# Hypergraph convolution and routed expert feed-forward layer over a batch of graphs

A Trainium2 kernel in raw Bass, and a series of changes to it. Each change is traced through the code, then its result is given.

The kernel is a software pipeline over N graphs. Each call of `body` runs the hypergraph convolution of graph g (`conv`), the feed-forward part of graph f = g − 1 (`ffn`) and the loading and normalising of graph g + 1 (`prep`), and `steps` peels the first body and the last two from the loop. SP moves data, the tensor engine multiplies and transposes into eight PSUM banks that several stages share, ScalarE and the vector engine evacuate the banks as high and low parts, and GpSimd computes statistics and residual sums. The on-chip buffers, among them `outb`, `x1k`, `x2` and the four `silu` slots, are reused from one graph to the next. Order between engines comes from hand-placed semaphores; most grow by a fixed amount per graph, which `wait(eng, s, g, per, k)` turns into a wait for g · per + k.

## The inputs

The reference program's inputs, by name, type and shape:

~~~text
x: float32 [16, 512, 256]
adj: float32 [16, 512, 512]
L0_gnn_W1: float32 [512, 256]
L0_gnn_b1: float32 [512]
L0_gnn_gamma: float32 [512]
L0_gnn_beta: float32 [512]
L0_gnn_W2: float32 [256, 512]
L0_gnn_b2: float32 [256]
L0_ffn_router_w: float32 [256, 4]
L0_ffn_router_b: float32 [4]
L0_ffn_expert_w: float32 [4, 256, 256]
L0_ffn_expert_b: float32 [4, 256]
L0_ffn_out_w: float32 [256, 256]
L0_ffn_out_b: float32 [256]
L0_ffn_norm_w: float32 [256]
~~~

## The kernel

This version passes the check below. Parts that the changes do not touch are left out, as marked.

~~~python
from contextlib import ExitStack
import concourse.bass as bass
from concourse import mybir
ALU = mybir.AluOpType
ACT = mybir.ActivationFunctionType
F32 = mybir.dt.float32
F16 = mybir.dt.float16
BF16 = mybir.dt.bfloat16
I32 = mybir.dt.int32
X = mybir.AxisListType.X
RMAX = bass.bass_isa.ReduceOp.max
P = 128
EPS_LN = 1e-5
EPS_RMS = 1e-6
XS = 2.0 ** 11
A2S = 2.0 ** -9
HS = 2.0 ** 10
WS = 2.0 ** 13
VS = 2.0 ** -19
def build(nc, x, adj, wrow, w1t, b1, gamma, beta, w2t, b2, rw, rb, ew, eb, ow, ob, nw, out):
    N, C, D = x.shape
    DH = w1t.shape[1]
    NE = ew.shape[1]
    CT, KD, KH = C // P, D // P, DH // P
    CG = 2
    assert (C, D, DH, NE) == (512, 256, 512, 4)
    with ExitStack() as ctx:
        def sb(name, shape, dt):
            return ctx.enter_context(nc.sbuf_tensor(name, shape, dt))
        def sem(name):
            return ctx.enter_context(nc.semaphore(name))
        bank = [ctx.enter_context(nc.psum_tensor(f"bank{i}", [P, 512], F32)) for i in range(8)]
        HT_BANK, A1_BANK, D_BANK, A2_BANK = (0, 2, 3, 1), (0, 2), 4, (3, 1)
        A3_BANK, HNT_BANK, V_BANK, U_BANK, B3_BANK = (0, 2, 3, 1), (4, 0, 4, 0), (1, 2), (3, 4), (1, 4)
        XT_BANK, R_BANK, E_BANK, CT_BANK, O_BANK = (5, 6), 7, (5, 6, 7, 5, 6, 7, 5, 6), (7, 5), (6, 7)
# ... lines 36 to 119 left out
        w_in, c_pool, c_dve, c_act, c_pe = (sem(n) for n in ("w_in", "c_pool", "c_dve", "c_act", "c_pe"))
        x_in, adj_in, out_st = sem("x_in"), sem("adj_in"), sem("out_st")
        ht_rdy, a3_rdy, hnt_rdy = sem("ht_rdy"), sem("a3_rdy"), sem("hnt_rdy")
        a1_rdy, a2_rdy, v_rdy, u_rdy, b3_rdy = (sem(n) for n in ("a1_rdy", "a2_rdy", "v_rdy", "u_rdy", "b3_rdy"))
# ... lines 124 to 129 left out
        xs_hi, th_dn = sem("xs_hi"), sem("th_dn")
        silu_dn = sem("silu_dn")
        h_made, be_max, be_dn, xs_lo, xstat, lg_dn, arg_dn, mask_dn = (
            sem(n) for n in ("h_made", "be_max", "be_dn", "xs_lo", "xstat", "lg_dn", "arg_dn", "mask_dn"))
# ... lines 134 to 137 left out
        ystat = sem("ystat")
        a2_lo, v_lo, xt_lo, ct_lo, y_dn = (sem(n) for n in ("a2_lo", "v_lo", "xt_lo", "ct_lo", "y_dn"))
        comb_st = sem("comb_st")
        xrs_st, yrs_st = sem("xrs_st"), sem("yrs_st")
        hrs_st = sem("hrs_st")
        rr_st = sem("rr_st")
        xb_st = sem("xb_st")
        w_cur, x1_kept, x2o_dn = sem("w_cur"), sem("x1_kept"), sem("x2o_dn")
        out_rdy = sem("out_rdy")
        def wait(eng, s, g, per, k):
            v = g * per + k
            if not isinstance(v, int) or v > 0:
                eng.wait_ge(s, v)
        def steps(eng, body, prep):
            body(eng, 0, True, False, True)
            with eng.Fori(1, N - 1) as g:
                body(eng, g, True, True, True)
            body(eng, N - 1, True, True, False)
            body(eng, N, False, True, False)
        block = ctx.enter_context(nc.Block())
        NW = 16 * 16
        @block.sync
        def _(sp):
            sp.dma_start(xin[:, :, :], x[0].rearrange("(t p) d -> p t d", p=P)).then_inc(x_in, 16)
            sp.dma_start(adjin[:, :, :], adj[0].rearrange("(t p) e -> p t e", p=P)).then_inc(adj_in, 16)
            for dst, src in (
                (w2f[:, :, :], w2t.rearrange("(k p) f -> p k f", p=P)),
                (gam[:, :], gamma), (bet[:, :], beta),
                (w1f[:, :, :], w1t.rearrange("(k p) h -> p k h", p=P)),
                (ewf[:, :, :].rearrange("p k (e h) -> p k e h", e=NE), ew.rearrange("(k p) e h -> p k e h", p=P)),
                (owf[:, :, :], ow.rearrange("(k p) h -> p k h", p=P)),
                (rwf[:, :, :], rw.rearrange("(k p) e -> p k e", p=P)),
                (ebrow[:, :], eb), (wf[:, :, :], wrow),
                (b1b[:, :], b1.to_broadcast([P, DH])),
                (b2b[:, 0, :], b2.to_broadcast([P, D])), (obb[:, 0, :], ob.to_broadcast([P, D])),
                (nwb[:, :], nw.to_broadcast([P, D])), (rbb[:, 0, :], rb.to_broadcast([P, NE])),
            ):
                sp.dma_start(dst, src).then_inc(w_in, 16)
            def body(sp, g, conv, ffn, prep):
                if prep:
                    wait(sp, h_made, g, 1, 1)
                    sp.dma_start(adjin[:, :, :], adj[g + 1].rearrange("(t p) e -> p t e", p=P)).then_inc(adj_in, 16)
                    wait(sp, xb_st, g, 2, 2)
                    sp.dma_start(xin[:, :, :], x[g + 1].rearrange("(t p) d -> p t d", p=P)).then_inc(x_in, 16)
                if ffn:
                    f = g - 1
                    for j in range(2):
                        wait(sp, out_rdy, f, 2, j + 1)
                        sp.dma_start(out[f].rearrange("(t p) d -> p t d", p=P)[:, CG * j:CG * j + CG, :],
                                     outb[:, CG * j:CG * j + CG, :]).then_inc(out_st, 16)
            steps(sp, body, None)
            sp.wait_ge(out_st, 32 * N)
        NWEIGHTS = 14
        @block.gpsimd
        def _(gp):
            tt = nc.gpsimd.tensor_tensor
            nc.gpsimd.memset(ident[:, :], 0.0).then_inc(c_pool, 1)
            nc.gpsimd.memset(ident16[:, :], 0.0).then_inc(c_pool, 1)
            nc.gpsimd.memset(tri[:, :, :, :], 1.0).then_inc(c_pool, 1)
            for t, v in ((epsln, EPS_LN), (epsrms, EPS_RMS), (mhalf, -0.5), (mone, -1.0), (invd, 1.0 / D)):
                nc.gpsimd.memset(t[:, :], v).then_inc(c_pool, 1)
            gp.wait_ge(c_pool, 8)
            for m in (ident, ident16):
                gp.affine_select(out=m[:, :], in_=m[:, :], compare_op=ALU.not_equal, fill=1.0, base=0,
                                 pattern=[[-1, P]], channel_multiplier=1).then_inc(c_pool, 1)
            gp.affine_select(out=tri[:, :, :, :], in_=tri[:, :, :, :], compare_op=ALU.is_gt, fill=0.0, base=0,
                             pattern=[[0, CT], [1, NE], [-1, NE]], channel_multiplier=0).then_inc(c_pool, 1)
            def root(stat, mv, ve, rs, nm, nb, sem_st, g, per, k, s, stat_per, stat_k):
                wait(gp, stat, g, stat_per, stat_k)
                tt(ve[:, s], mv[:, s, 1], epsln[:, s], ALU.add).then_inc(sem_st, 1)
                tt(nm[:, s], mv[:, s, 0], mone[:, s], ALU.mult).then_inc(sem_st, 1)
                wait(gp, sem_st, g, per, k + 2)
                tt(rs[:, s], ve[:, s], mhalf[:, s], ALU.pow).then_inc(sem_st, 1)
                wait(gp, sem_st, g, per, k + 3)
                tt(nb[:, s], nm[:, s], rs[:, s], ALU.mult).then_inc(sem_st, 1)
            ALL = slice(0, CT)
            def prep_x(g):
                wait(gp, d_rdy, g - 1, 1, 1)
                root(xstat, xmv, xve, xrs, xnm, xnb, xrs_st, g, 4, 0, ALL, 1, 1)
                nc.gpsimd.tensor_copy(wcur[:, :, :], wparts[:, g, :, :]).then_inc(w_cur, 1)
            def make_xb(g):
                wait(gp, xn_dn, g, 4, 4)
                wait(gp, x1_dn, g - 1, 4, 4)
                tt(xb[:, :, :], xin[:, :, :], xn[:, :, :], ALU.add).then_inc(xb_st, 1)
                wait(gp, xb_st, g, 2, 1)
                tt(xb[:, :, :], xb[:, :, :], b2b[:, :, :], ALU.add).then_inc(xb_st, 1)
            gp.wait_ge(c_dve, 1)
            nc.gpsimd.partition_all_reduce(pmax[:, :], mags[:, :], P, RMAX).then_inc(c_pool, 1)
            gp.wait_ge(c_dve, 2)
            prep_x(0)
            make_xb(0)
            def body(gp, g, conv, ffn, prep):
                f = g - 1
                if ffn:
                    wait(gp, x2_dn, f, 4, 4)
                    wait(gp, y_dn, f - 1, 2, 2)
                    wait(gp, out_rdy, f - 1, 2, 2)
                    tt(x2o[:, :, :], x2[:, :, :], obb[:, :, :], ALU.add).then_inc(x2o_dn, 1)
                    nc.gpsimd.tensor_copy(x1k[:, :, :], x1[:, :, :]).then_inc(x1_kept, 1)
                if prep:
                    prep_x(g + 1)
                if conv:
                    for t in range(CT):
                        root(hstat, hmv, hve, hrs, hnm, hnb, hrs_st, g, 16, 4 * t, slice(t, t + 1), 4, t + 1)
                if ffn:
                    wait(gp, sq_dn, f, 4, 4)
                    tt(yms[:, :], yss[:, :], invd[:, :], ALU.mult).then_inc(rr_st, 1)
                    wait(gp, rr_st, f, 3, 1)
                    tt(yme[:, :], yms[:, :], epsrms[:, :], ALU.add).then_inc(rr_st, 1)
                    wait(gp, rr_st, f, 3, 2)
                    tt(yrr[:, :], yme[:, :], mhalf[:, :], ALU.pow).then_inc(rr_st, 1)
                if conv:
                    root(ystat, ymv, yve, yrs, ynm, ynb, yrs_st, g, 4, 0, ALL, 1, 1)
                if ffn:
                    for j in range(2):
                        s = slice(CG * j, CG * j + CG)
                        wait(gp, yf_dn, f, 4, CG * j + CG)
                        if j == 0:
                            wait(gp, out_st, f - 1, 32, 32)
                        tt(outb[:, s, :], yf[:, s, :], x1k[:, s, :], ALU.add).then_inc(out_rdy, 1)
                if prep:
                    make_xb(g + 1)
            steps(gp, body, None)
        @block.scalar
        def _(act):
            af = nc.scalar.activation
            def prep_x(g):
                wait(act, xrs_st, g, 4, 4)
                wait(act, xb_st, g - 1, 2, 2)
                wait(act, xs_lo, g - 1, 1, 1)
                for t in range(CT):
                    af(xn[:, t, :], xin[:, t, :], ACT.Identity, bias=xnb[:, t:t + 1],
                       scale=xrs[:, t:t + 1]).then_inc(xn_dn, 1)
                wait(act, xn_dn, g, 4, 4)
                wait(act, a1_rdy, g - 1, 2, 2)
                af(xsh[:, :, :], xn[:, :, :], ACT.Copy, scale=XS).then_inc(xs_hi, 1)
            act.wait_ge(c_pool, 8)
            af(ysq[:, 0:1], epsln[:, 0:1], ACT.Silu).then_inc(c_act, 1)
            prep_x(0)
            act.wait_ge(c_dve, 3)
            for i, (full, hi) in enumerate(((w1f, w1h), (w2g, w2h), (ewf, ewh), (owf, owh), (rwf, rwh))):
                af(hi[:, :, :], full[:, :, :], ACT.Copy, scale=wsc[:, i:i + 1]).then_inc(c_act, 1)
            def hi_rows(dst, src, t, scale, s_hi):
                af(dst, src, ACT.Copy, scale=scale).then_inc(s_hi, 1)
            def expert(act, f, i):
                wait(act, e_rdy, f, 8, i + 1)
                if i < 4:
                    wait(act, comb_st, f - 1, 16, 16)
                else:
                    wait(act, comb_st, f, 16, 4 * ((i - 4) // 2) + 4)
                af(silu[:, i % 4, :], bank[E_BANK[i]][:, :], ACT.Silu, scale=ksc[:, 2:3]).then_inc(silu_dn, 1)
            def relu(act, g, t):
                wait(act, z_dn, g, 4, t + 1)
                af(r[:, t, :], z[:, t, :], ACT.Relu).then_inc(relu_dn, 1)
            def norm_h(act, g, t):
                wait(act, hrs_st, g, 16, 4 * t + 4)
                af(hn[:, t, :], r[:, t, :], ACT.Identity, bias=hnb[:, t:t + 1],
                   scale=hrs[:, t:t + 1]).then_inc(hn_dn, 1)
            def hnt_part(act, g, t):
                wait(act, hnt_rdy, g, 4, t + 1)
                af(hnth[:, t, :], bank[HNT_BANK[t]][:, :], ACT.Copy, scale=HS).then_inc(hnt_hi, 1)
            def v_part(act, g, j):
                wait(act, v_rdy, g, 2, j + 1)
                af(vh[:, CG * j:CG * j + CG, :], bank[V_BANK[j]][:, :].rearrange("p (t d) -> p t d", t=CG),
                   ACT.Copy, scale=VS).then_inc(v_hi, 1)
            def ct_part(act, f, j):
                wait(act, ct_rdy, f, 2, j + 1)
                af(cth[:, :, 256 * j:256 * j + 256], bank[CT_BANK[j]][:, :].rearrange("p (k c) -> p k c", k=KD),
                   ACT.Copy).then_inc(ct_hi, 1)
            def squares(act, f, j):
                wait(act, y_dn, f, 2, j + 1)
                if j == 0:
                    wait(act, rr_st, f - 1, 3, 3)
                for t in range(CG * j, CG * j + CG):
                    wait(act, sq_dn, f, 4, t)
                    af(ysq[:, :], y[:, t, :], ACT.Square, accum_out=yss[:, t:t + 1]).then_inc(sq_dn, 1)
            def body(act, g, conv, ffn, prep):
                f = g - 1
                if conv:
                    wait(act, be_max, g - 1, 1, 1)
                    for k in range(CT):
                        wait(act, ht_rdy, g, 4, k + 1)
                        af(ht16[:, k, :], bank[HT_BANK[k]][:, 0:256].bitcast(F16), ACT.Copy,
                           accum_out=deg[:, k:k + 1]).then_inc(ht_cp, 1)
                if ffn:
                    wait(act, yrs_st, f, 4, 4)
                    wait(act, x2o_dn, f - 1, 1, 1)
                    for t in range(CT):
                        af(x2[:, t, :], x1[:, t, :], ACT.Identity, bias=ynb[:, t:t + 1],
                           scale=yrs[:, t:t + 1]).then_inc(x2_dn, 1)
                if conv:
                    wait(act, be_dn, g, 1, 1)
                    for e in range(CT):
                        if e % CG == 0:
                            wait(act, a1_rdy, g, 2, e // CG + 1)
                        af(a1h[:, e, :], bank[A1_BANK[e // CG]][:, 256 * (e % CG):256 * (e % CG) + 256], ACT.Copy,
                           scale=be[:, e:e + 1]).then_inc(a1_hi, 1)
                if ffn:
                    for j in range(2):
                        wait(act, xt_rdy, f, 2, j + 1)
                        af(xth[:, :, 256 * j:256 * j + 256],
                           bank[XT_BANK[j]][:, :].rearrange("p (k c) -> p k c", k=KD),
                           ACT.Copy, scale=XS).then_inc(xt_hi, 1)
                if conv:
                    for k in range(KD):
                        wait(act, a2_rdy, g, 2, k + 1)
                        af(a2h[:, k, :], bank[A2_BANK[k]][:, :], ACT.Copy, scale=A2S).then_inc(a2_hi, 1)
                if ffn:
                    wait(act, arg_dn, f, 1, 1)
                    af(th[:, :, :], arg[:, :, :], ACT.Tanh).then_inc(th_dn, 1)
                    expert(act, f, 0)
                    expert(act, f, 1)
                if prep:
                    prep_x(g + 1)
                if conv:
                    relu(act, g, 0)
                    relu(act, g, 1)
                    relu(act, g, 2)
                    norm_h(act, g, 0)
                    relu(act, g, 3)
                    norm_h(act, g, 1)
                if ffn:
                    expert(act, f, 2)
                if conv:
                    norm_h(act, g, 2)
                if ffn:
                    expert(act, f, 3)
                if conv:
                    norm_h(act, g, 3)
                if ffn:
                    for i in range(4, 8):
                        expert(act, f, i)
                if conv:
                    hnt_part(act, g, 0)
                    hnt_part(act, g, 1)
                    hnt_part(act, g, 2)
                    v_part(act, g, 0)
                    hnt_part(act, g, 3)
                if ffn:
                    ct_part(act, f, 0)
                if conv:
                    v_part(act, g, 1)
                if ffn:
                    ct_part(act, f, 1)
                    squares(act, f, 0)
                if conv:
                    for e in range(CT):
                        if e % CG == 0:
                            wait(act, u_rdy, g, 2, e // CG + 1)
                        af(uh[:, e, :], bank[U_BANK[e // CG]][:, 256 * (e % CG):256 * (e % CG) + 256], ACT.Copy,
                           scale=be[:, e:e + 1]).then_inc(u_hi, 1)
                if ffn:
                    squares(act, f, 1)
            steps(act, body, None)
        @block.vector
        def _(dve):
            v = nc.vector
            TT, TS, STT = v.tensor_tensor, v.tensor_scalar, v.scalar_tensor_tensor
            own = sem("dve_setup")
            count = [0]
            def done(ins):
                count[0] += 1
                ins.then_inc(own, 1)
                dve.wait_ge(own, count[0])
            def prep_h(g):
                wait(dve, adj_in, g, 16, 16)
                wait(dve, u_rdy, g - 1, 2, 2)
                TS(h16[:, :, :], adjin[:, :, :], 0.0, None, ALU.not_equal).then_inc(h_made, 1)
            def prep_x_stats(g):
                wait(dve, x_in, g, 16, 16)
                for t in range(CT):
                    v.bn_stats(xbn[:, t, :], xin[:, t, :]).then_inc(xbn_dn, 1)
            def prep_x_aggr(g):
                wait(dve, xbn_dn, g, 4, 4)
                wait(dve, xrs_st, g - 1, 4, 4)
                v.memset(spare[:, :], 0.0)
                for t in range(CT):
                    ins = v.bn_aggr(xmv[:, t, :], xbn[:, t, :])
                ins.then_inc(xstat, 1)
            def prep_x_lo(g):
                wait(dve, xs_hi, g, 1, 1)
                STT(xsl[:, :, :], xn[:, :, :], XS, xsh[:, :, :], ALU.mult, ALU.subtract).then_inc(xs_lo, 1)
# ... lines 420 to 432 left out
            def magnitude(col, src, rows, n, scale):
                done(STT(absbuf[0:rows, 0:n], src, -1.0, src, ALU.mult, ALU.max))
                done(v.reduce_max(mags[0:rows, col:col + 1], absbuf[0:rows, 0:n], X))
                if scale != 1.0:
                    done(TS(mags[0:rows, col:col + 1], mags[0:rows, col:col + 1], scale, None, ALU.mult))
# ... lines 438 to 482 left out
            def combine(f, t):
                for e in range(NE):
                    src = silu[:, (2 * t + e // 2) % 4, D * (e % 2):D * (e % 2) + D]
                    m = mask[:, t, e:e + 1]
                    if e % 2 == 0:
                        wait(dve, silu_dn, f, 8, 2 * t + e // 2 + 1)
                    if e == 0:
                        TS(comb[:, t, :], src, m, None, ALU.mult).then_inc(comb_st, 1)
                    else:
                        wait(dve, comb_st, f, 16, 4 * t + e)
                        STT(comb[:, t, :], src, m, comb[:, t, :], ALU.mult, ALU.add).then_inc(comb_st, 1)
            def z_part(g, t):
                wait(dve, a3_rdy, g, 4, t + 1)
                STT(z[:, t, :], bank[A3_BANK[t]][:, :], dna[:, t:t + 1], b1b[:, :], ALU.mult, ALU.add).then_inc(z_dn, 1)
            def h_stats(g, t):
                wait(dve, relu_dn, g, 4, t + 1)
                v.bn_stats(hbn[:, t, :], r[:, t, :]).then_inc(hbn_dn, 1)
            def h_aggr(g, t):
                v.bn_aggr(hmv[:, t, :], hbn[:, t, :]).then_inc(hstat, 1)
            def hnt_part(g, t):
                wait(dve, hnt_hi, g, 4, t + 1)
                STT(hntl[:, t, :], bank[HNT_BANK[t]][:, :], HS, hnth[:, t, :], ALU.mult, ALU.subtract).then_inc(hnt_lo, 1)
            def v_part(g, j):
                wait(dve, v_hi, g, 2, j + 1)
                s = slice(CG * j, CG * j + CG)
                STT(vl[:, s, :], bank[V_BANK[j]][:, :].rearrange("p (t d) -> p t d", t=CG), VS, vh[:, s, :],
                    ALU.mult, ALU.subtract).then_inc(v_lo, 1)
            def ct_part(f, j):
                wait(dve, ct_hi, f, 2, j + 1)
                s = slice(256 * j, 256 * j + 256)
                TT(ctl[:, :, s], bank[CT_BANK[j]][:, :].rearrange("p (k c) -> p k c", k=KD), cth[:, :, s],
                   ALU.subtract).then_inc(ct_lo, 1)
            def y_part(f, j):
                wait(dve, o_rdy, f, 2, j + 1)
                if j == 0:
                    wait(dve, x2o_dn, f, 1, 1)
                s = slice(CG * j, CG * j + CG)
                STT(y[:, s, :], bank[O_BANK[j]][:, :].rearrange("p (t d) -> p t d", t=CG), ksc[:, 3:4], x2o[:, s, :],
                    ALU.mult, ALU.add).then_inc(y_dn, 1)
            def body(dve, g, conv, ffn, prep):
                f = g - 1
                if conv:
# ... lines 525 to 551 left out
                if conv:
                    for k in range(KD):
                        wait(dve, a2_hi, g, 2, k + 1)
                        STT(a2l[:, k, :], bank[A2_BANK[k]][:, :], A2S, a2h[:, k, :], ALU.mult,
                            ALU.subtract).then_inc(a2_lo, 1)
                if prep:
                    prep_x_stats(g + 1)
                if ffn:
# ... lines 560 to 563 left out
                    TT(ldf[:, :, :, :], lg[:, :, :].unsqueeze(2).to_broadcast([P, CT, NE, NE]),
                       lg[:, :, :].unsqueeze(3).to_broadcast([P, CT, NE, NE]), ALU.subtract).then_inc(r_step, 1)
                if prep:
                    prep_x_aggr(g + 1)
                if ffn:
# ... lines 569 to 587 left out
                    combine(f, 0)
                if prep:
                    prep_x_lo(g + 1)
                if conv:
# ... lines 592 to 635 left out
                if ffn:
                    y_part(f, 1)
                if prep:
                    prep_h(g + 1)
                if conv:
                    wait(dve, xb_st, g, 2, 2)
                    if ffn:
                        wait(dve, x1_kept, f, 1, 1)
                    for j in range(2):
                        wait(dve, b3_rdy, g, 2, j + 1)
                        for t in range(CG * j, CG * j + CG):
                            STT(x1[:, t, :], bank[B3_BANK[j]][:, 256 * (t % CG):256 * (t % CG) + 256],
                                dnb[:, t:t + 1], xb[:, t, :], ALU.mult, ALU.add).then_inc(x1_dn, 1)
                        for t in range(CG * j, CG * j + CG):
                            wait(dve, x1_dn, g, 4, t + 1)
                            v.bn_stats(ybn[:, t, :], x1[:, t, :]).then_inc(ybn_dn, 1)
                if ffn:
                    wait(dve, rr_st, f, 3, 3)
                    for t in range(CT):
                        if t == 1 and conv:
                            wait(dve, ybn_dn, g, 4, 4)
                        STT(yf[:, t, :], y[:, t, :], yrr[:, t:t + 1], nwb[:, :], ALU.mult, ALU.mult).then_inc(yf_dn, 1)
                        if t == 1 and conv:
                            for a in range(CT):
                                ins = v.bn_aggr(ymv[:, a, :], ybn[:, a, :])
                            ins.then_inc(ystat, 1)
                elif conv:
                    wait(dve, ybn_dn, g, 4, 4)
                    v.memset(spare[:, :], 0.0)
                    for a in range(CT):
                        ins = v.bn_aggr(ymv[:, a, :], ybn[:, a, :])
                    ins.then_inc(ystat, 1)
            steps(dve, body, None)
        @block.tensor
        def _(pe):
            mm = nc.tensor.matmul
            def three(outp, lh, ll, rh, rl, first, last):
                mm(outp, lh, rh, start=first, stop=False)
                mm(outp, lh, rl, start=False, stop=False)
                return mm(outp, ll, rh, start=False, stop=last)
            pe.wait_ge(w_in, 16 * NWEIGHTS)
            for k in range(KH):
                ins = mm(bank[0][0:1, 0:D], bet[:, k:k + 1], w2f[:, k, :], start=(k == 0), stop=(k == KH - 1))
            ins.then_inc(c_pe, 1)
            def experts(f, t):
                for p in range(2):
                    i = 2 * t + p
                    b = bank[E_BANK[i]][:, :]
                    if i == 2:
                        wait(pe, lg_dn, f, 1, 1)
                    if i >= 3:
                        wait(pe, silu_dn, f, 8, i - 2)
                    mm(b, ones[:, :], ebias[:, 512 * p:512 * p + 512], start=True, stop=False)
                    for k in range(KD):
                        ins = three(b, xth[:, k, P * t:P * t + P], xtl[:, k, P * t:P * t + P],
                                    ewh[:, k, 512 * p:512 * p + 512], ewl[:, k, 512 * p:512 * p + 512], False, k == KD - 1)
                    ins.then_inc(e_rdy, 1)
            def transposed_h(g, t):
                wait(pe, hn_dn, g, 4, t + 1)
                if t >= 2:
                    wait(pe, hnt_lo, g, 4, t - 1)
                for k in range(KH):
                    ins = nc.tensor.transpose(bank[HNT_BANK[t]][:, P * k:P * k + P], hn[:, t, P * k:P * k + P], ident[:, :])
                ins.then_inc(hnt_rdy, 1)
            def v_tile(g, t):
                wait(pe, hnt_lo, g, 4, t + 1)
                if t == 0:
                    wait(pe, z_dn, g, 4, 4)
                b = bank[V_BANK[t // CG]][:, D * (t % CG):D * (t % CG) + D]
                mm(b, ones[:, :], vbias[:, :], start=True, stop=False)
                for k in range(KH):
                    ins = three(b, hnth[:, t, P * k:P * k + P], hntl[:, t, P * k:P * k + P], w2h[:, k, :], w2l[:, k, :],
                                False, k == KH - 1)
                if t % CG == CG - 1:
                    ins.then_inc(v_rdy, 1)
            def transposed_comb(f, j):
                if j == 0:
                    wait(pe, silu_dn, f, 8, 6)
                wait(pe, comb_st, f, 16, 4 * (CG * j + CG))
                for k in range(KD):
                    for t in range(CG):
                        ins = nc.tensor.transpose(bank[CT_BANK[j]][:, 256 * k + P * t:256 * k + P * t + P],
                                                  comb[:, CG * j + t, P * k:P * k + P], ident[:, :])
                ins.then_inc(ct_rdy, 1)
            def out_product(f, j):
                wait(pe, ct_lo, f, 2, j + 1)
                for t in range(CG * j, CG * j + CG):
                    b = bank[O_BANK[j]][:, D * (t % CG):D * (t % CG) + D]
                    for k in range(KD):
                        ins = three(b, cth[:, k, P * t:P * t + P], ctl[:, k, P * t:P * t + P], owh[:, k, :], owl[:, k, :],
                                    k == 0, k == KD - 1)
                ins.then_inc(o_rdy, 1)
            def incidence(g, banks, weights, hi, lo, s_rdy):
                for e in range(CT):
                    b = bank[banks[e // CG]][:, D * (e % CG):D * (e % CG) + D]
                    for k in range(CT):
                        mm(b, weights[:, k, P * e:P * e + P], hi[:, k, :], start=(k == 0), stop=False)
                        ins = mm(b, weights[:, k, P * e:P * e + P], lo[:, k, :], start=False, stop=(k == CT - 1))
                    if e % CG == CG - 1:
                        ins.then_inc(s_rdy, 1)
            def body(pe, g, conv, ffn, prep):
                f = g - 1
                if conv:
                    wait(pe, h_made, g, 1, 1)
                    for k in range(CT):
                        s, per, n = ((hnt_lo, 4, 4), (v_lo, 2, 2), (u_lo, 4, 2), (x1_dn, 4, 2))[k]
                        wait(pe, s, g - 1, per, n)
                        for c in range(CT):
                            ins = nc.tensor.transpose(bank[HT_BANK[k]][:, 0:256].bitcast(F16)[:, P * c:P * c + P],
                                                      h16[:, c, P * k:P * k + P], ident16[:, :])
                        ins.then_inc(ht_rdy, 1)
                    wait(pe, xs_lo, g, 1, 1)
                    wait(pe, ht_cp, g, 4, 2)
                    incidence(g, A1_BANK, h16, xsh, xsl, a1_rdy)
                    wait(pe, ht_cp, g, 4, 4)
                    wait(pe, w_cur, g, 1, 1)
                    wait(pe, x1_dn, g - 1, 4, 4)
                    for t in range(CT):
                        for k in range(CT):
                            ins = mm(bank[D_BANK][:, 4 * t:4 * t + 3], ht16[:, k, P * t:P * t + P], wcur[:, k, :],
                                     start=(k == 0), stop=(k == CT - 1))
                    ins.then_inc(d_rdy, 1)
                if ffn:
                    for j in range(2):
                        wait(pe, x2_dn, f, 4, CG * j + CG)
                        if j == 1:
                            wait(pe, y_dn, f - 1, 2, 2)
                        for k in range(KD):
                            for t in range(CG):
                                ins = nc.tensor.transpose(bank[XT_BANK[j]][:, 256 * k + P * t:256 * k + P * t + P],
                                                          x2[:, CG * j + t, P * k:P * k + P], ident[:, :])
                        ins.then_inc(xt_rdy, 1)
                if conv:
                    wait(pe, a1_lo, g, 4, 4)
                    for d in range(KD):
                        for k in range(CT):
                            mm(bank[A2_BANK[d]][:, :], a1h[:, k, P * d:P * d + P], ht16[:, k, :], start=(k == 0), stop=False)
                            ins = mm(bank[A2_BANK[d]][:, :], a1l[:, k, P * d:P * d + P], ht16[:, k, :], start=False,
                                     stop=(k == CT - 1))
                        ins.then_inc(a2_rdy, 1)
                if ffn:
                    wait(pe, xt_lo, f, 2, 2)
                    for t in range(CT):
                        for k in range(KD):
                            ins = three(bank[R_BANK][:, NE * t:NE * t + NE], xth[:, k, P * t:P * t + P],
                                        xtl[:, k, P * t:P * t + P], rwh[:, k, :], rwl[:, k, :], k == 0, k == KD - 1)
                    ins.then_inc(lg_rdy, 1)
                    experts(f, 0)
                if conv:
                    wait(pe, a2_lo, g, 2, 2)
                    for t in range(CT):
                        for k in range(KD):
                            ins = three(bank[A3_BANK[t]][:, :], a2h[:, k, P * t:P * t + P], a2l[:, k, P * t:P * t + P],
                                        w1h[:, k, :], w1l[:, k, :], k == 0, k == KD - 1)
                        ins.then_inc(a3_rdy, 1)
                if ffn:
                    for t in range(1, CT):
                        experts(f, t)
                if conv:
                    transposed_h(g, 0)
                    transposed_h(g, 1)
                    v_tile(g, 0)
                    transposed_h(g, 2)
                    v_tile(g, 1)
                    transposed_h(g, 3)
                    v_tile(g, 2)
                if ffn:
                    transposed_comb(f, 0)
                if conv:
                    v_tile(g, 3)
                if ffn:
                    transposed_comb(f, 1)
                    out_product(f, 0)
                if conv:
                    wait(pe, v_lo, g, 2, 2)
                    incidence(g, U_BANK, h16, vh, vl, u_rdy)
                if ffn:
                    out_product(f, 1)
                if conv:
                    wait(pe, u_lo, g, 4, 4)
                    incidence(g, B3_BANK, ht16, uh, ul, b3_rdy)
            pe.wait_ge(c_pool, 11)
            pe.wait_ge(c_dve, 4)
            steps(pe, body, None)
def kernel(x, adj, L0_gnn_W1, L0_gnn_b1, L0_gnn_gamma, L0_gnn_beta, L0_gnn_W2, L0_gnn_b2, L0_ffn_router_w,
           L0_ffn_router_b, L0_ffn_expert_w, L0_ffn_expert_b, L0_ffn_out_w, L0_ffn_out_b, L0_ffn_norm_w):
    import numpy as np
    import concourse.bacc as bacc
    from concourse.bass_utils import run_bass_kernel_spmd
    def arr(a):
        return np.ascontiguousarray(a)
    x, adj = np.asarray(x), np.asarray(adj)
    n, c, d = x.shape
    dh = L0_gnn_b1.shape[0]
    ne = L0_ffn_expert_w.shape[0]
    arrays = {
        "x": arr(x),
        "adj": arr(adj),
        "wrow": arr(adj[:, 0, :].reshape(n, c // P, P).transpose(2, 0, 1)),
        "w1t": arr(np.asarray(L0_gnn_W1).T),
        "b1": arr(np.asarray(L0_gnn_b1).reshape(1, dh)),
# ... lines 837 to 849 left out
    args = [nc.dram_tensor(k, a.shape, mybir.dt.from_np(a.dtype), kind="ExternalInput").ap() for k, a in arrays.items()]
    res = nc.dram_tensor("out", (n, c, d), F32, kind="ExternalOutput").ap()
# ... lines 852 to 855 left out
~~~

## The check

Each version is built for the chip and then run in the instruction-level simulator with its race detector on. The run must end, and the outputs must be finite and agree with the reference within bounds. A version can fail by a data race (a PSUM bank conflict among them), a semaphore race, a deadlock, NaN or inf, wrong values, a read of memory that it has not written, or a refusal by the build. The simulator fills memory that was never written with NaN and refuses most reads of bytes that still belong to an earlier tile.

## Change 1, to the kernel above

~~~diff
--- before.py
+++ after.py
@@ -709,8 +709,6 @@
                 if t % CG == CG - 1:
                     ins.then_inc(v_rdy, 1)
             def transposed_comb(f, j):
-                if j == 0:
-                    wait(pe, silu_dn, f, 8, 6)
                 wait(pe, comb_st, f, 16, 4 * (CG * j + CG))
                 for k in range(KD):
                     for t in range(CG):
~~~

The change removes the tensor engine's wait on `silu_dn` ahead of the first half of `transposed_comb`, leaving the wait on `comb_st`. Two things are to be checked: whether the SiLU of expert 5 has finished reading bank 7 before `transposed_comb(f, 0)` writes it in the steps with `conv` set, and whether the same order holds in the last step, where `conv` is false.

`E_BANK[5]` and `CT_BANK[0]` are both 7, and the SiLU of expert 5 takes `silu_dn` to 8f + 6. With `conv` set, the tensor engine runs `v_tile(g, 2)` before `transposed_comb(f, 0)`, and `v_tile(g, 2)` waits for `hnt_lo` ≥ 4g + 3. The vector engine raises `hnt_lo` after `wait(dve, hnt_hi, g, 4, t + 1)`, and ScalarE raises `hnt_hi` behind `for i in range(4, 8):`, its experts 4 to 7. The TensorE page of the Trainium skill calls ScalarE's queue strict FIFO, so expert 5 has left bank 7 in these steps.

`body(eng, N, False, True, False)` skips the convolution's calls, and `experts(f, 3)` is followed directly by `transposed_comb(f, 0)`. The largest `silu_dn` wait in `experts` is i − 2 = 5 at i = 7, which proves experts 0 to 4 only. The kept wait asks for `comb_st` ≥ 16f + 8, reached by `combine(f, 1)`, whose own waits need `silu_dn` ≥ 8f + 4. Expert 5 waits for `e_rdy` and `comb_st` ≥ 16f + 4, neither of which concerns the transposes. The tensor engine's write and ScalarE's read of bank 7 are unordered.

Verdict: it fails with a data race.

Result: the version failed with a data race.

~~~text
PsumBankConflict: PSUM bank conflict (core 0): Activation READ(bank7) and the earlier PE WRITE(bank7) both use PSUM bank 7, partitions 0-31, and nothing orders them: the earlier instruction is PE instruction #5672 and engine Activation is only synchronized with PE instructions through #5654. Two engines may not access one 2048-byte PSUM bank within the same 32-partition quadrant at the same time, reads included and whether or not their bytes overlap (here partitions 0-127 on PE and 0-127 on Activation): the bank is one single-ported RAM per partition and the hardware does not arbitrate. On trn2 the NEFF runs to completion and NRT reports TRAINIUM_NC_ERROR_TYPE_PSUM_COLLISION (NRT_EXEC_COMPLETED_WITH_ERR, code 1004), a colliding read can return corrupted data and a colliding Activation or DVE write is mostly dropped; measured for every pairing of a PE write, an Activation read or write and a DVE read or write in one block, clean across quadrants and across banks. Order the two with a semaphore wait, or put them on different banks. (neuron-cc's scheduler fences such pairs, in a pass concourse does not run; Tile serializes the accesses to each PSUM bank.)
[cut]
~~~

## Change 2, to the kernel above

~~~diff
--- before.py
+++ after.py
@@ -281,9 +281,7 @@
                 af(dst, src, ACT.Copy, scale=scale).then_inc(s_hi, 1)
             def expert(act, f, i):
                 wait(act, e_rdy, f, 8, i + 1)
-                if i < 4:
-                    wait(act, comb_st, f - 1, 16, 16)
-                else:
+                if i >= 4:
                     wait(act, comb_st, f, 16, 4 * ((i - 4) // 2) + 4)
                 af(silu[:, i % 4, :], bank[E_BANK[i]][:, :], ACT.Silu, scale=ksc[:, 2:3]).then_inc(silu_dn, 1)
             def relu(act, g, t):
~~~

The change removes the wait on the previous graph's `comb_st` from `expert` for the first four experts and keeps the wait for the last four. Two things are to be checked: whether `combine` has finished reading all four `silu` slots for `f - 1` before `expert(f, 0)` to `expert(f, 3)` overwrite them, and whether the remaining `comb_st` wait covers each slot reused within `f`.

`combine` reads slot `(2 * t + e // 2) % 4` and raises `comb_st` four times per tile, so all reads for f − 1 are finished at 16(f − 1) + 16 = 16f. In the body that handles f − 1, the tensor engine runs `transposed_comb(f - 1, 1)`, whose wait `4 * (CG * j + CG)` is 16 with j = 1, a total of 16f. `experts(f, 0)` stands in the following body, behind that wait in the tensor engine's stream. `expert` still opens with `wait(act, e_rdy, f, 8, i + 1)`, and `e_rdy` cannot reach 8f + 1 before `comb_st` has reached 16f. The SiLU writes of experts 0 to 3 follow every read for f − 1.

Experts 4 to 7 write slots 0 to 3 again. `combine(f, 0)` reads slots 0 and 1 and brings `comb_st` to 16f + 4; `combine(f, 1)` reads slots 2 and 3 and brings it to 16f + 8. The kept wait asks for 16f + 4 at i = 4 and 5 and for 16f + 8 at i = 6 and 7. Each slot has been read before it is reused.

Verdict: it passes the check.

Result: the version passed the check.

## Change 3, on top of change 2

~~~diff
--- before.py
+++ after.py
@@ -252,8 +252,6 @@
                     for j in range(2):
                         s = slice(CG * j, CG * j + CG)
                         wait(gp, yf_dn, f, 4, CG * j + CG)
-                        if j == 0:
-                            wait(gp, out_st, f - 1, 32, 32)
                         tt(outb[:, s, :], yf[:, s, :], x1k[:, s, :], ALU.add).then_inc(out_rdy, 1)
                 if prep:
                     make_xb(g + 1)
@@ -756,8 +754,6 @@
                 if ffn:
                     for j in range(2):
                         wait(pe, x2_dn, f, 4, CG * j + CG)
-                        if j == 1:
-                            wait(pe, y_dn, f - 1, 2, 2)
                         for k in range(KD):
                             for t in range(CG):
                                 ins = nc.tensor.transpose(bank[XT_BANK[j]][:, 256 * k + P * t:256 * k + P * t + P],
~~~

The change removes GpSimd's wait on `out_st` ahead of the adds into `outb`, and the tensor engine's wait on `y_dn` ahead of the second pair of `x2` transposes. Two things are to be checked: whether `y_part(f - 1, 0)` has finished reading bank 6 before the transposes write it, and whether the output DMAs of `f - 1` have finished reading `outb` before the adds overwrite it.

`XT_BANK[1]` and `O_BANK[0]` are both 6. The transposes wait for `x2_dn`, which follows `yrs_st` ≥ 4f + 4 and so `ystat` ≥ f + 1. The vector engine raises `ystat` behind `rr_st` 3f, GpSimd gives 3f after `sq_dn` 4f, and `squares(f - 1, 1)` waits for `y_dn` 2f. Bank 6 has been read.

With `prep`, SP issues the load of `x[g + 1]` behind the output DMAs of f − 1, and GpSimd's `prep_x(g + 1)`, ahead of the adds, waits through `xstat` and `x_in` for it. Each transfer spans 128 partitions and 16 engines; the DMA page of the Trainium skill says an engine's semaphore write lands after its earlier writes. `outb` is free there.

`body(eng, N - 1, True, True, False)` loads nothing. The last load stands ahead of the output DMAs of N − 3, so it covers `out_st` 32(N − 3) only. The j = 0 add of f = N − 2 waits for `yf_dn` 4f + 2, while the first DMA of N − 3, which ends at 32(N − 3) + 16, may still read `outb[:, 0:2, :]`.

Verdict: it fails with a data race.

Result: the version failed with a data race.

~~~text
RaceCondition: Single-core race (core 0)
WRITE(outb) without proper synchronization with prior op READ(outb) that updates out_st to 432, but this WRITE only waited on out_st >= 416. The prior op is SDMA packets on HWDGE queue of SP (qSPDynamicHW) engines 0,1,2,3,4,5,6,7,8,9,10,11,12,13,14,15 (#72 on engine 0).
Prior Instruction I-106 :  SP DMACopy out=[dt.float32@out_set:R[SP_tmp_104][[256, 128], [32768, 2], [1, 256]], R64[SP_bcreg1_lo:SP_bcreg1_hi]] in=[dt.float32@outb_set:[[1024, 128], [256, 2], [1, 256]], R64[SP_bcreg1_lo:SP_bcreg1_hi]] queue=qSPDynamicHW mode=Copy oob_is_err=True cce_op=AluOpType.bypass single_packet=False ant_dge_precooked=True  update:S[out_st]+=16
[cut]
~~~
